# A change to a kernel

A Trainium2 kernel in raw Bass. Each change is traced through the code before it is run; then its result is given, and at the end why.

## The inputs

From the reference program:

~~~python
kernel_name = 'mk_audio_tower_d1_tok_audfeat1024_r4_b6c59b'
~~~

The reference program's inputs, by name, type and shape:

~~~text
x: float32 [8, 750, 256]
L0_attn_bind_key: float32 [256]
L0_attn_unbind_key: float32 [256]
L0_attn_gate: float32 [1]
L0_attn_decay: float32 []
L0_ffn_integration_weight: float32 [256]
L0_ffn_mu: float32 [256]
L0_ffn_router_w1: float32 [256, 64]
L0_ffn_router_b1: float32 [64]
L0_ffn_router_w2: float32 [64, 8]
L0_ffn_router_b2: float32 [8]
L0_ffn_halt_w1: float32 [256, 64]
L0_ffn_halt_b1: float32 [64]
L0_ffn_halt_w2: float32 [64, 1]
L0_ffn_halt_b2: float32 [1]
L0_ffn_expert_w1: float32 [8, 512, 64]
L0_ffn_expert_b1: float32 [8, 64]
L0_ffn_expert_w2: float32 [8, 64, 768]
L0_ffn_expert_b2: float32 [8, 768]
L0_ffn_shared_w1: float32 [512, 64]
L0_ffn_shared_b1: float32 [64]
L0_ffn_shared_w2: float32 [64, 768]
L0_ffn_shared_b2: float32 [768]
L0_ffn_shared_weight: float32 []
L0_ffn_refine_w1: float32 [256, 512]
L0_ffn_refine_b1: float32 [512]
L0_ffn_refine_w2: float32 [512, 256]
L0_ffn_refine_b2: float32 [256]
~~~

## The kernel

This version passes the check below. Parts that the changes do not touch are left out, as marked.

~~~python
import concourse.bass as bass
from concourse import mybir
from contextlib import ExitStack
P = 128
BATCH, SEQ, D = 8, 750, 256
SEG, DIL = 256, 2
NS = -(-SEQ // SEG)
NT = BATCH * NS
TAIL = (SEQ - (NS - 1) * SEG + DIL - 1) // DIL
E, HID, REF = 8, 64, 512
KD = D // P
EC = E * HID // P
PC = EC - 1
ORDER = [1, 2, 3, 4, 5, 6, 0, 7]
REP, NREP = 36, 4
MR = (NREP - 1) * REP + E
BR = 3
LN_EPS = 1e-5
_KEPT = [[("ident", P), ("part", 6), ("decay", 1), ("gate", 1), ("sw", 1), ("b1r", 1),
          ("w2r", E), ("b2r", E), ("mu", D), ("iw", D), ("rb2", D), ("w2h", 1), ("b1e", EC), ("b1s", 1),
          ("rb1", REF // P), ("hb2", 1), ("w1r", KD * HID)],
         [("w1s", 2 * KD * P), ("w1e", 2 * KD * E * HID)],
         [("r1", KD * REF)]]
_STAGED = [[("bind", KD * D), ("unbind", KD * D)],
           [("expand", PC * P), ("ends", 2 * P), ("w2a", 3 * 3 * D), ("w2b", 3 * 3 * D)],
           [("r2", REF // P * D), ("w2e", PC * 3 * D)]]
_ALL = sum(_KEPT + _STAGED, [])
def _columns(groups):
    return sum(n for group in groups for _, n in group)
def _offsets():
    at, out = 0, {}
    for name, n in _ALL:
        out[name] = (at, n)
        at += n
    return out
OFF = _offsets()
NKEPT, NSTAGED = _columns(_KEPT), _columns(_STAGED)
TAN, RB = BR * BR * D, BR * D
NWORK = NS * (TAN + RB) + 2 * BR * D + 2 * BR * D + 2 * D
class Tile:
    def __init__(self, b, s, low=None):
        self.b, self.s = b, s
        self.n = b * NS + s
        self.low = self.n if low is None else low
    def at(self, k):
        q, s = divmod(self.s + k, NS)
        return Tile(self.b + q, s, self.low + k)
    def exists(self):
        return not isinstance(self.n, int) or 0 <= self.n < NT
def passed(eng, sem, tile, back=0, per=1, step=None):
    step = per if step is None else step
    if tile.low - back < 0:
        assert isinstance(tile.n, int)
        return
    eng.wait_ge(sem, (tile.n - back) * per + step)
PARTS = [slice(0, 2), slice(2, PC)]
ENDS = [slice(0, HID), slice(HID, P)]
def audio_layer(nc, x, params, out):
    fp32, f32r, bf16 = mybir.dt.float32, mybir.dt.float32r, mybir.dt.bfloat16
    u32 = mybir.dt.uint32
    ALU, ACT, AX = mybir.AluOpType, mybir.ActivationFunctionType, mybir.AxisListType
    ctx = ExitStack()
    with ctx:
        def sb(name, shape, dt=fp32):
            return ctx.enter_context(nc.sbuf_tensor(name, shape, dt))
        def ps(name, cols):
            return ctx.enter_context(nc.psum_tensor(name, [P, cols], fp32))
        def sem(name):
            return ctx.enter_context(nc.semaphore(name))
        par = sb("par", [P, NKEPT])
        work = sb("work", [P, NWORK])
        def pv(name, rows=P):
            a, n = OFF[name]
            return par[0:rows, a:a + n]
        def staged(name, rows=P):
            a, n = OFF[name]
            return work[0:rows, a - NKEPT:a - NKEPT + n]
# ... lines 78 to 86 left out
        SK = HID + 2
# ... lines 88 to 96 left out
        small = sb("small", [P, 8])
        half, hb2h, dcol, swc, omsw, ebuf = (small[:, i:i + 1] for i in range(6))
        eps_t = sb("eps_t", [P, 1])
        mhalf_t = sb("mhalf_t", [P, 1])
        ib = sb("ib", [P, D])
        tan = [work[:, s * TAN:(s + 1) * TAN].rearrange("p (a j d) -> p a j d", a=BR, j=BR)
               for s in range(NS)]
        w0 = NS * TAN
        rb = [work[:, w0 + s * RB:w0 + (s + 1) * RB].rearrange("p (j d) -> p j d", j=BR)
              for s in range(NS)]
        w0 += NS * RB
        pq = work[:, w0:w0 + 2 * BR * D].rearrange("p (j a d) -> p j a d", j=BR, a=2)
        w0 += 2 * BR * D
        ga = pq.rearrange("p j a d -> p (j a d)")[:, 0:BR * D].rearrange("p (j d) -> p j d", j=BR)
        gw = work[:, w0:w0 + BR * D].rearrange("p (j d) -> p j d", j=BR)
        w0 += BR * D
        sp2 = work[:, w0:w0 + BR * D].rearrange("p (j d) -> p j d", j=BR)
        w0 += BR * D
        acc = work[:, w0:w0 + 2 * D].rearrange("p (a d) -> p a d", a=2)
        assert w0 + 2 * D == NWORK
        spare = work[:, NSTAGED:NSTAGED + 3 * 3 * D]
        assert NSTAGED + 3 * 3 * D <= NWORK
        xa = [sb(f"xa{s}", [P, D]) for s in range(NS)]
# ... lines 120 to 171 left out
        u1 = sb("u1", [P, D])
        t1 = sb("t1", [P, D])
        t2 = sb("t2", [P, D])
        x2 = sb("x2", [P, D])
        x2T = sb("x2T", [P, KD, P])
        rg = sb("rg", [P, REF // P, P])
        rgp = [sb(f"rg_{w}", [P, REF // P, P], f32r) for w in ("hi", "lo")]
        yt = sb("yt", [P, D])
        y = [sb(f"y{s}", [P, D]) for s in range(NS)]
        ctl = [ps("ctl0", 1024), ps("ctl1", 1024)]
        refined = ctl[0][:, 3 * D:4 * D]
        pa = ps("pa", 512)
        pb = ps("pb", 512)
        cd = ps("cd", 1024)
        pc, pd = cd[:, 0:512], cd[:, 512:1024]
        pr = ps("pr", 512) if False else None
        par_in = [sem(f"par_in{i}") for i in range(len(_KEPT))]
        stage_in = [sem(f"stage_in{i}") for i in range(len(_STAGED))]
        x_in = [sem(f"x_in{s}") for s in range(NS)]
        y_out = [sem(f"y_out{s}") for s in range(NS)]
        pad_zero, set_dve, set_act, set_pe, set_pool = (
            sem(n) for n in ("pad_zero", "set_dve", "set_act", "set_pe", "set_pool"))
        dve_link = sem("dve_link")
        (xT_ps, score_ps, eT_ps, att_ps, xnT_ps, retr_ps, xfT_ps, rh_ps, lg_ps, mT_ps, me_ps, s1_ps, e1_ps,
         halt1_ps, u1_ps, x1T_ps, s2_ps, e2_ps, halt2_ps, u2_ps, x2T_ps, rl1_ps, rl2_ps) = (
            sem(n) for n in ("xT_ps score_ps eT_ps att_ps xnT_ps retr_ps xfT_ps rh_ps lg_ps mT_ps me_ps s1_ps "
                             "e1_ps halt1_ps u1_ps x1T_ps s2_ps e2_ps halt2_ps u2_ps x2T_ps rl1_ps rl2_ps").split())
        (xT_sb, ex_sb, eT_sb, xfT_sb, rh_sb, tw_sb, mT_sb, me_sb, s1_sb, e1_sb, th1_sb, u1_sb, x1T_sb, s2_sb,
         e2_sb, th2_sb, u2_sb, x2T_sb, rg_sb, ln1_sb, ln2_sb, gh1_sb, gh2_sb,
         rgh_sb) = (
            sem(n) for n in ("xT_sb ex_sb eT_sb xfT_sb rh_sb tw_sb mT_sb me_sb s1_sb e1_sb th1_sb u1_sb x1T_sb "
                             "s2_sb e2_sb th2_sb u2_sb x2T_sb rg_sb ln1_sb ln2_sb gh1_sb gh2_sb rgh_sb").split())
        (smax_v, mv1_v, xn_v, scan_v, mv2_v, xf_v, dif_v, mask_v, hm1_v, x1_v, hm2_v, abs1_v, abs2_v,
         x2_v, y_v, gl1_v, gl2_v, pq1_v, sl1_v, sl2_v, en1_v, en2_v) = (
            sem(n) for n in ("smax_v mv1_v xn_v scan_v mv2_v xf_v dif_v mask_v hm1_v x1_v hm2_v abs1_v "
                             "abs2_v x2_v y_v gl1_v gl2_v pq1_v sl1_v sl2_v en1_v en2_v").split())
        vpe1_g, rs1_g, hx_g, vpe2_g, rs2_g, u0_g, bs_g, base_g, hl1_g, hl2_g, u1_g, rgl_g = (
            sem(n) for n in "vpe1_g rs1_g hx_g vpe2_g rs2_g u0_g bs_g base_g hl1_g hl2_g u1_g rgl_g".split())
        block = ctx.enter_context(nc.Block())
        def pairs(tile, j, c):
            return mexp[tile.s][:, 0:2 * PC, :].rearrange("p (c j) m -> p j c m", j=2)[:, j, c, :]
        def run(slot):
            for t in range(-2, NT + 3):
                slot(Tile(t // NS, t % NS))
        @block.sync
        def _(sp):
            def load(groups, i, dst, first, done):
                a = _columns(groups[0:i])
                z = a + _columns(groups[i:i + 1])
                sp.dma_start(dst[:, a:z], params[:, first + a:first + z]).then_inc(done[i], 16)
            x_pairs = x.rearrange("(r two) d -> r (two d)", two=DIL)
            load(_STAGED, 0, work, NKEPT, stage_in)
            load(_KEPT, 0, par, 0, par_in)
            for s in range(2):
                sp.dma_start(xa[s][:, :], x_pairs[s * P:(s + 1) * P, 0:D]).then_inc(x_in[s], 16)
            load(_STAGED, 1, work, NKEPT, stage_in)
            load(_STAGED, 2, work, NKEPT, stage_in)
            load(_KEPT, 1, par, 0, par_in)
            load(_KEPT, 2, par, 0, par_in)
            sp.wait_ge(pad_zero, 1)
            def slot(t):
                z, o = t.at(3), t.at(-3)
                if z.exists() and z.low > 1:
                    rows = TAIL if z.s == NS - 1 else P
                    passed(sp, att_ps, z, back=NS)
                    src = x_pairs[bass.ds(z.b * (SEQ // DIL) + z.s * P, rows), 0:D]
                    sp.dma_start(xa[z.s][0:rows, :], src).then_inc(x_in[z.s], 16)
                if o.exists():
                    passed(sp, y_v, o)
                    sp.dma_start(out[bass.ds(o.n * P, P), :], y[o.s][:, :]).then_inc(y_out[o.s], 16)
            run(slot)
            for s in range(NS):
                sp.wait_ge(y_out[s], 16 * BATCH)
        @block.gpsimd
        def _(pool):
            TT = nc.gpsimd.tensor_tensor
# ... lines 248 to 252 left out
            pool.wait_ge(set_pool, 2)
            def mask_lo(tile, j, done, gl_v, read, back):
                passed(pool, gl_v, tile)
                passed(pool, me_sb, tile, per=2, step=j + 1)
                passed(pool, read, tile, back=back, per=BR, step=j + 2)
                for c in PARTS if j == 0 else [slice(0, PC)]:
                    TT(hm[1][:, j, c, :], gl[:, c, :], pairs(tile, j, c), ALU.mult).then_inc(done, 1)
            def slot(t):
                f, n, m, o = t.at(1), t.at(-1), t.at(-2), t.at(-3)
                if t.exists():
                    for j in range(2):
                        mask_lo(t, j, hl1_g, gl1_v, *((u2_ps, 2) if m.exists() else (u1_ps, 1)))
                if o.exists():
                    passed(pool, rgh_sb, o)
                    passed(pool, rl2_ps, o, back=1)
                    TT(rgp[1][:, :, :], rg[:, :, :], rgp[0][:, :, :].bitcast(fp32), ALU.subtract).then_inc(rgl_g, 1)
                if f.exists():
                    passed(pool, mv1_v, f)
                    TT(vpe1[:, :], mv1[:, 1:2], eps_t[:, :], ALU.add).then_inc(vpe1_g, 1)
                    passed(pool, vpe1_g, f)
                    TT(rs1[:, :], vpe1[:, :], mhalf_t[:, :], ALU.pow).then_inc(rs1_g, 1)
                    passed(pool, xn_v, f)
                    passed(pool, mv2_v, f, back=1)
                    TT(hx[:, :], h[:, :], xn[:, :], ALU.add).then_inc(hx_g, 1)
                if m.exists():
                    passed(pool, x1_v, m)
                    passed(pool, x2_v, m, back=1)
                    TT(u1[:, :], x1[m.s][:, :], pv("mu"), ALU.subtract).then_inc(u1_g, 1)
                if t.exists():
                    passed(pool, y_v, t, back=NS)
                    TT(base[t.s][:, :], h2[:, :], xf[t.s][:, :], ALU.add).then_inc(bs_g, 1)
                    passed(pool, bs_g, t)
                    TT(base[t.s][:, :], base[t.s][:, :], ib[:, :], ALU.add).then_inc(base_g, 1)
                if n.exists():
                    after = (u1_ps, -1) if t.exists() else (u2_ps, 1)
                    mask_lo(n, 0, hl2_g, gl2_v, *after)
                if f.exists():
                    passed(pool, mv2_v, f)
                    TT(vpe2[:, :], mv2[:, 1:2], eps_t[:, :], ALU.add).then_inc(vpe2_g, 1)
                    passed(pool, vpe2_g, f)
                    TT(rs2[:, :], vpe2[:, :], mhalf_t[:, :], ALU.pow).then_inc(rs2_g, 1)
                if n.exists():
                    mask_lo(n, 1, hl2_g, gl2_v, *after)
                if f.exists():
                    passed(pool, xf_v, f)
                    passed(pool, x1_v, f, back=NS)
                    TT(u0[f.s][:, :], xf[f.s][:, :], pv("mu"), ALU.subtract).then_inc(u0_g, 1)
                    if f.low == 0:
                        pool.wait_ge(stage_in[2], 16)
                        pool.wait_ge(set_act, 3)
                        for name, w in (("r2", r2), ("w2e", w2e)):
                            flat = [p[:, :, :].rearrange("p c m -> p (c m)") for p in w]
                            last = TT(flat[1], staged(name), flat[0].bitcast(fp32), ALU.subtract)
                        last.then_inc(set_pool, 1)
            run(slot)
        @block.tensor
        def _(pe):
# ... lines 310 to 316 left out
            pe.wait_ge(par_in[0], 16)
            def hidden(dst, rows, w, chunks, rhs, nk, done=None):
                for c in chunks:
                    for q in range(nk):
                        last = mm(dst[0:rows, c * P:(c + 1) * P], w[:, q, c, :], rhs[:, q, :],
                                  start=(q == 0), stop=(q == nk - 1))
                if done is not None:
                    last.then_inc(done, 1)
            def shared_control(dst, sa, sb, done, ncols):
                for a in range(0, ncols, 512):
                    z = min(ncols, a + 512)
                    mm(dst[:, a:z], sa[:, :], w2sa[:, a:z], start=True, stop=False)
                    last = mm(dst[:, a:z], sb[:, :], w2sb[:, a:z], start=False, stop=True)
                last.then_inc(done, 1)
            def expert_control(dst, j, tile, hi_v, end_v, lo_g, done, ncols):
                spans = [(a, min(ncols, a + 512)) for a in range(0, ncols, 512)]
                rows = MR if j == 0 else P
# ... lines 334 to 344 left out
                for a, z in spans:
                    for c in range(PC):
                        if j == 0 and a == 0 and c == PARTS[1].start:
                            passed(pe, lo_g, tile, per=3, step=2)
                        last = mm(dst[:, a:z], hm[1][:, j, c, :], w2e[0][:, c, a:z], start=False,
                                  stop=(c == PC - 1))
                last.then_inc(done, 1)
            def slot(t):
                z, f, n, m, o = t.at(2), t.at(1), t.at(-1), t.at(-2), t.at(-3)
# ... lines 354 to 552 left out
        def _(act):
            AF = nc.scalar.activation
            act.wait_ge(par_in[0], 16)
            AF(dcol, pv("decay"), ACT.Exp, scale=-1.0)
            AF(swc, pv("sw"), ACT.Exp, scale=-1.0).then_inc(set_act, 1)
            def constants():
                AF(identb[:, :], ident, ACT.Copy)
                act.wait_ge(stage_in[1], 16)
                AF(expandb[:, :, :].rearrange("p c m -> p (c m)"), staged("expand", E), ACT.Copy)
                AF(endsb[:, :, :].rearrange("p c m -> p (c m)"), staged("ends", E), ACT.Copy)
                AF(w2b[:, :, :].rearrange("p c m -> p (c m)"), staged("w2b"), ACT.Copy)
                AF(w2a[:, :, :].rearrange("p c m -> p (c m)"), staged("w2a"), ACT.Copy).then_inc(set_act, 1)
            def state(dst, cols, tile, ps_sem, done, read):
                passed(act, ps_sem, tile)
                passed(act, read, tile, back=1)
                AF(dst[:, :, :].rearrange("p k m -> p (k m)"), pc[:, 0:cols], ACT.Copy).then_inc(done, 1)
            def shared_units(tile, s_ps, s_sb, sh, sa, sb, halt_ps, sl_v):
                passed(act, s_ps, tile)
                passed(act, halt_ps, tile, back=1)
                passed(act, sl_v, tile, back=1)
                AF(sh[:, :], pb[:, 0:P], ACT.Gelu, bias=pv("b1s"))
                AF(sa[0:HID, :], pb[0:HID, 0:P], ACT.Gelu, bias=pv("b1s", HID))
                AF(sb[0:HID, :], pb[0:HID, 0:P], ACT.Gelu, bias=pv("b1s", HID)).then_inc(s_sb, 1)
            def expert_units(tile, e_ps, e_sb):
                passed(act, e_ps, tile)
                for c in range(EC):
                    a = OFF["b1e"][0] + c
                    last = AF(ge[:, c, :], pa[:, c * P:(c + 1) * P], ACT.Gelu, bias=par[:, a:a + 1])
                    if c % (EC // 2) == EC // 2 - 1:
                        last.then_inc(e_sb, 1)
            def hi_part(tile, e_sb, gh_sb):
                passed(act, e_sb, tile, per=2)
                AF(gh[:, :, :], ge[:, :, :], ACT.Copy).then_inc(gh_sb, 1)
            def unit(tile, j, done, ps_sem, ctl_t, kinds):
                passed(act, ps_sem, tile, per=BR, step=j + 1)
                AF(tan[tile.s][:, 0:kinds, j, :], ctl_t[:, 0:kinds * D].rearrange("p (a d) -> p a d", a=kinds),
                   ACT.Tanh, scale=0.5)
                AF(rb[tile.s][:, j, :], ctl_t[:, 0:D], ACT.Relu).then_inc(done, 1)
            def slot(t):
                z, f, n, m, o = t.at(2), t.at(1), t.at(-1), t.at(-2), t.at(-3)
                if t.exists():
                    passed(act, en2_v, t, back=NS, per=2)
                    passed(act, hl2_g, t, back=NS, per=3)
                    for i, (lo, hi) in enumerate(((0, 4), (4, 2 * PC + 1))):
                        passed(act, me_ps, t, per=2, step=i + 1)
                        AF(mexp[t.s][:, lo:hi, :].rearrange("p c m -> p (c m)"), cd[:, lo * P:hi * P],
                           ACT.Copy).then_inc(me_sb, 1)
                        if i == 0:
                            hi_part(t, e1_sb, gh1_sb)
                    passed(act, dif_v, t)
                    AF(tw[:, :], dif[:, :], ACT.Tanh, scale=0.5).then_inc(tw_sb, 1)
                    if t.low == 0:
                        act.wait_ge(set_dve, 2)
                        act.wait_ge(set_pool, 3)
                    passed(act, x2_v, t, back=NS)
                    unit(t, 0, u1_sb, u1_ps, ctl[0], 2)
                if f.exists():
                    passed(act, eT_ps, f)
                    passed(act, att_ps, f, back=1)
                    AF(eT[:, :], pc[:, 0:P], ACT.Copy).then_inc(eT_sb, 1)
                    if f.low == 0:
                        constants()
                if t.exists():
                    passed(act, halt1_ps, t)
                    AF(th1[:, t.s:t.s + 1], pb[:, 0:1], ACT.Tanh, scale=0.5, bias=hb2h).then_inc(th1_sb, 1)
                if o.exists():
                    passed(act, rl1_ps, o)
                    passed(act, rgl_g, o, back=1)
                    for c in range(REF // P):
                        a = OFF["rb1"][0] + c
                        last = AF(rg[:, c, :], ctl[1][:, 512 + c * P:512 + (c + 1) * P], ACT.Gelu,
                                  bias=par[:, a:a + 1])
                    last.then_inc(rg_sb, 1)
                    passed(act, rg_sb, o)
                    passed(act, rl2_ps, o, back=1)
                    AF(rgp[0][:, :, :], rg[:, :, :], ACT.Copy).then_inc(rgh_sb, 1)
                if t.exists():
                    unit(t, 1, u1_sb, u1_ps, ctl[1], 2)
                if t.exists():
                    unit(t, 2, u1_sb, u1_ps, ctl[0], 2)
                if n.exists():
                    state(x1T, 2 * D, n, x1T_ps, x1T_sb, e2_ps)
                if z.exists():
                    passed(act, xT_ps, z)
                    AF(xT[:, :, :].rearrange("p k m -> p (k m)"), pc[:, 0:D], ACT.Copy).then_inc(xT_sb, 1)
                if n.exists():
                    shared_units(n, s2_ps, s2_sb, sh2, sa2, sb2, halt2_ps, sl2_v)
                    if t.exists():
                        passed(act, hm1_v, t, per=3)
                        passed(act, gl1_v, t)
                    else:
                        passed(act, hm2_v, n, back=1, per=3)
                        passed(act, gl2_v, n, back=1)
                    expert_units(n, e2_ps, e2_sb)
                    hi_part(n, e2_sb, gh2_sb)
                    passed(act, pq1_v, n)
                    unit(n, 0, u2_sb, u2_ps, ctl[1], 3)
                nc.scalar.preload_act_table_set("natural_log_exp_and_others")
                if m.exists():
                    passed(act, abs2_v, m)
                    AF(tan[m.s][:, 0, :, :], tan[m.s][:, 0, :, :], ACT.Ln, scale=0.5, bias=half).then_inc(ln2_sb, 1)
                if t.exists():
                    passed(act, abs1_v, t)
                    AF(tan[t.s][:, 0, :, :], tan[t.s][:, 0, :, :], ACT.Ln, scale=0.5, bias=half).then_inc(ln1_sb, 1)
                if z.exists():
                    passed(act, smax_v, z)
                    passed(act, eT_ps, z, back=1)
                    AF(ex[:, :], sc[:, :], ACT.Exp, bias=nmx[:, z.s:z.s + 1],
                       accum_out=esum[:, z.s:z.s + 1]).then_inc(ex_sb, 1)
                nc.scalar.preload_act_table_set("gelu_and_others")
                if f.exists() and f.low == 0:
                    act.wait_ge(stage_in[2], 16)
                    AF(r2[0][:, :, :].rearrange("p c m -> p (c m)"), staged("r2"), ACT.Copy)
                    AF(w2e[0][:, :, :].rearrange("p c m -> p (c m)"), staged("w2e"), ACT.Copy).then_inc(set_act, 1)
                if n.exists():
                    passed(act, halt2_ps, n)
                    AF(th2[:, n.s:n.s + 1], pb[:, 0:1], ACT.Tanh, scale=0.5, bias=hb2h).then_inc(th2_sb, 1)
                    unit(n, 1, u2_sb, u2_ps, ctl[0], 3)
                if f.exists():
                    state(xfT, D, f, xfT_ps, xfT_sb, e1_ps)
                if f.exists():
                    passed(act, rh_ps, f)
                    AF(rh[:, :], pd[0:HID, 0:P], ACT.Gelu, bias=pv("b1r", HID)).then_inc(rh_sb, 1)
                if m.exists():
                    state(x2T, D, m, x2T_ps, x2T_sb, rl1_ps)
                if n.exists():
                    unit(n, 2, u2_sb, u2_ps, ctl[1], 3)
                if f.exists():
                    shared_units(f, s1_ps, s1_sb, sh1, sa1, sb1, halt1_ps, sl1_v)
                if f.exists():
                    passed(act, mT_ps, f)
                    passed(act, u2_ps, f, back=NS, per=BR)
                    AF(end[f.s][0:MR, :, 1, :], pc[0:MR, 0:2 * P].rearrange("p (j m) -> p j m", j=2), ACT.Copy)
                    AF(maskT[:, :, :].rearrange("p j m -> p (j m)"), pc[0:E, 0:2 * P], ACT.Copy).then_inc(mT_sb, 1)
                    if n.exists():
                        passed(act, hm2_v, n, per=3)
# ... lines 689 to 695 left out
        def _(dve):
            V = nc.vector
            links = [0]
            def link(ins):
                links[0] += 1
                ins.then_inc(dve_link, 1)
                dve.wait_ge(dve_link, links[0])
# ... lines 703 to 713 left out
            link(V.tensor_scalar(decays[:, :], decays[:, :], dcol, None, ALU.mult))
            link(V.tensor_scalar(swc, swc, 1.0, None, ALU.add))
            link(V.reciprocal(swc, swc))
            link(V.tensor_scalar(omsw, swc, -1.0, 1.0, ALU.mult, ALU.add))
            for s in range(NS):
                link(V.tensor_copy(w3[s][:, 0:1], swc))
            link(V.tensor_scalar(hb2h, pv("hb2"), 0.5, None, ALU.mult))
            for s in (sb1, sb2):
                V.tensor_copy(s[HID:SK, :], ones[HID:SK, :])
            dve.wait_ge(set_pe, 1)
            V.tensor_scalar(mix[:, :, :].rearrange("p k m -> p (k m)"), pa[:, :], pv("gate"), None,
                            ALU.mult).then_inc(set_dve, 1)
            part = [par[:, OFF["part"][0] + i:OFF["part"][0] + i + 1] for i in range(6)]
            def split_shared():
                dve.wait_ge(set_act, 2)
                low = spare.rearrange("p (k m) -> p k m", k=3)
                link(V.tensor_tensor(spare, staged("w2b"), w2b[:, :, :].rearrange("p k m -> p (k m)").bitcast(fp32),
                                     ALU.subtract))
                for k in range(3):
                    last = V.tensor_scalar(low[:, k, :], low[:, k, :], part[3 + k], None, ALU.mult)
                link(last)
                for k in range(3):
                    last = V.scalar_tensor_tensor(w2b[:, k, :], w2b[:, k, :].bitcast(fp32), part[k], low[:, k, :],
                                                  ALU.mult, ALU.add)
                last.then_inc(set_dve, 1)
            def shared_lo(tile, s_sb, sh, sa, done):
                passed(dve, s_sb, tile)
                V.tensor_tensor(sa[HID:P, :], sh[0:HID, :], sa[0:HID, :].bitcast(fp32), ALU.subtract).then_inc(done, 1)
            def magnitude(tile, u_sb, done):
                passed(dve, u_sb, tile, per=BR)
                bits = tan[tile.s][:, 0, :, :].bitcast(u32)
                V.tensor_scalar(bits, bits, 0x7FFFFFFF, None, ALU.bitwise_and).then_inc(done, 1)
            def mask_hi(tile, j, e_sb, done, read, back):
                passed(dve, read, tile, back=back, per=BR, step=j + 2)
                for i, c in enumerate(PARTS if j == 0 else [slice(0, PC)]):
                    passed(dve, me_sb, tile, per=2, step=i + j + 1)
                    passed(dve, e_sb, tile, per=2, step=i + j + 1)
                    ins = V.tensor_tensor(hm[0][:, j, c, :], ge[:, c, :], pairs(tile, j, c), ALU.mult)
                    if i + j == 0:
                        ins.then_inc(done, 1)
                r = ENDS[j]
                twice = [HID, 2, P]
                V.tensor_tensor(end[tile.s][r, j, :, :], ge[r, PC:EC, :].to_broadcast(twice),
                                mexp[tile.s][r, 2 * PC:2 * PC + 1, :].to_broadcast(twice), ALU.mult).then_inc(done, 1)
            def end_lo(tile, gl_v, done):
                passed(dve, gl_v, tile)
                for j in range(2):
                    r = ENDS[j]
                    V.tensor_tensor(end[tile.s][ENDS[1 - j], j, 0, :], gl[r, PC, :], mexp[tile.s][r, 2 * PC, :],
                                    ALU.mult).then_inc(done, 1)
            def part_lo(tile, gh_sb, gl_v, read, back):
                passed(dve, gh_sb, tile)
                passed(dve, read, tile, back=back, per=3)
                V.tensor_tensor(gl[:, :, :], ge[:, :, :], gh[:, :, :].bitcast(fp32), ALU.subtract).then_inc(gl_v, 1)
            def output(o):
                passed(dve, rl2_ps, o)
                link(V.tensor_tensor(yt[:, :], refined, pv("iw"), ALU.mult))
                passed(dve, base_g, o)
                if o.b > 0:
                    dve.wait_ge(y_out[o.s], 16 * o.b)
                V.tensor_tensor(y[o.s][:, :], yt[:, :], base[o.s][:, :], ALU.add).then_inc(y_v, 1)
            def slot(t):
                z, f, n, m, o = t.at(2), t.at(1), t.at(-1), t.at(-2), t.at(-3)
                if m.exists() and not n.exists():
                    magnitude(m, u2_sb, abs2_v)
                if t.exists():
                    last_ps, last_g, back = (u2_ps, hl2_g, 2) if m.exists() else (u1_ps, hl1_g, 1)
                    mask_hi(t, 0, e1_sb, hm1_v, last_ps, back)
                    part_lo(t, gh1_sb, gl1_v, last_g, back)
                    mask_hi(t, 1, e1_sb, hm1_v, last_ps, back)
                    end_lo(t, gl1_v, en1_v)
                if n.exists():
                    passed(dve, pq1_v, n)
                    link(V.tensor_scalar(acc[:, :, :], pq[:, 0, :, :], w3[n.s][:, 0:1], None, ALU.mult))
                    for j in range(1, BR):
                        link(V.scalar_tensor_tensor(acc[:, :, :], pq[:, j, :, :], w3[n.s][:, j:j + 1], acc[:, :, :],
                                                    ALU.mult, ALU.add))
                    passed(dve, th1_sb, n)
                    link(V.tensor_scalar(nh[:, :], th1[:, n.s:n.s + 1], -0.5, -0.5, ALU.mult, ALU.add))
                    passed(dve, u0_g, n)
                    link(V.tensor_scalar(t1[:, :], u0[n.s][:, :], nh[:, :], None, ALU.mult))
                    V.tensor_tensor(v1[n.s][:, :], acc[:, 0, :], t1[:, :], ALU.mult)
                    link(V.tensor_tensor(t2[:, :], acc[:, 1, :], t1[:, :], ALU.mult))
                    V.scalar_tensor_tensor(x1[n.s][:, :], t2[:, :], 0.05, xf[n.s][:, :], ALU.mult,
                                           ALU.add).then_inc(x1_v, 1)
                if t.exists():
                    passed(dve, tw_sb, t)
                    V.tensor_scalar(w3[t.s][:, 1:2], tw[:, :], 0.5, 0.5, ALU.mult, ALU.add)
                    link(V.tensor_scalar(w3[t.s][:, 2:3], tw[:, :], -0.5, 0.5, ALU.mult, ALU.add))
                    link(V.tensor_scalar(w3[t.s][:, 1:3], w3[t.s][:, 1:3], omsw, None, ALU.mult))
                if f.exists():
                    passed(dve, ex_sb, f)
                    link(V.reciprocal(rinv[:, :], esum[:, f.s:f.s + 1]))
                    passed(dve, att_ps, f)
                    passed(dve, hx_g, f, back=1)
                    link(V.tensor_scalar(h[:, :], pd[:, 0:D], rinv[:, :], None, ALU.mult))
                    link(V.bn_stats(st[:, :], h[:, :]))
                    passed(dve, rs1_g, f, back=1)
                    V.bn_aggr(mv1[:, :], st[:, :]).then_inc(mv1_v, 1)
                if m.exists() and n.exists():
                    magnitude(m, u2_sb, abs2_v)
                if f.exists():
                    passed(dve, rs1_g, f)
                    passed(dve, mv1_v, f)
                    passed(dve, xnT_ps, f, back=1)
                    V.tensor_scalar(xn[:, :], h[:, :], mv1[:, 0:1], rs1[:, :], ALU.subtract,
                                    ALU.mult).then_inc(xn_v, 1)
                if m.exists():
                    for j in range(BR):
                        last = V.tensor_scalar(gw[:, j, :], tan[m.s][:, 1, j, :], 1.0, w3[m.s][:, j:j + 1],
                                               ALU.add, ALU.mult)
                    link(last)
                if t.exists():
                    magnitude(t, u1_sb, abs1_v)
                if o.exists() and n.exists():
                    output(o)
                if z.exists():
                    passed(dve, score_ps, z)
                    passed(dve, ex_sb, z, back=1)
                    link(V.tensor_scalar(sc[:, :], pd[:, 0:P], float(D) ** -0.5, None, ALU.mult, ALU.max,
                                         accum_out=smx[:, z.s:z.s + 1]))
                    V.tensor_scalar(nmx[:, z.s:z.s + 1], smx[:, z.s:z.s + 1], -1.0, None,
                                    ALU.mult).then_inc(smax_v, 1)
                if n.exists():
                    shared_lo(n, s2_sb, sh2, sa2, sl2_v)
                if f.exists():
                    passed(dve, xnT_ps, f)
                    for q in range(KD):
                        carry = 0.0 if f.s == 0 else holo[f.s - 1][:, q, P - 1:P]
                        if f.s and q == 0:
                            passed(dve, scan_v, f, back=1)
                        last = V.tensor_tensor_scan(holo[f.s][:, q, :], decays[:, :], pc[:, q * P:(q + 1) * P], carry,
                                                    ALU.mult, ALU.add)
                    last.then_inc(scan_v, 1)
                if m.exists():
                    link(V.scalar_tensor_tensor(ga[:, :, :], tan[m.s][:, 2, :, :], 1.0, gw[:, :, :], ALU.add, ALU.mult))
                    link(V.tensor_tensor(t1[:, :], ga[:, 0, :], ga[:, 1, :], ALU.add))
                if n.exists():
                    if t.exists():
                        mask_hi(n, 0, e2_sb, hm2_v, u1_ps, -1)
                        part_lo(n, gh2_sb, gl2_v, hl1_g, -1)
                        mask_hi(n, 1, e2_sb, hm2_v, u1_ps, -1)
                    else:
                        mask_hi(n, 0, e2_sb, hm2_v, u2_ps, 1)
                        part_lo(n, gh2_sb, gl2_v, hl2_g, 1)
                        mask_hi(n, 1, e2_sb, hm2_v, u2_ps, 1)
                    end_lo(n, gl2_v, en2_v)
                if f.exists():
                    passed(dve, retr_ps, f)
                    passed(dve, hx_g, f)
                    passed(dve, base_g, f, back=1)
                    link(V.tensor_tensor(h2[:, :], pd[:, 0:D], hx[:, :], ALU.add))
                    link(V.bn_stats(st[:, :], h2[:, :]))
                    V.bn_aggr(mv2[:, :], st[:, :]).then_inc(mv2_v, 1)
                if m.exists():
                    link(V.tensor_tensor(t1[:, :], t1[:, :], ga[:, 2, :], ALU.add))
                    link(V.scalar_tensor_tensor(t1[:, :], t1[:, :], 0.5, v1[m.s][:, :], ALU.mult, ALU.mult))
                if f.exists():
                    passed(dve, rs2_g, f)
                    passed(dve, mv2_v, f)
                    V.tensor_scalar(xf[f.s][:, :], h2[:, :], mv2[:, 0:1], rs2[:, :], ALU.subtract,
                                    ALU.mult).then_inc(xf_v, 1)
                    if f.low == 0:
                        split_shared()
                if m.exists():
                    passed(dve, ln2_sb, m)
                    link(V.tensor_tensor(sp2[:, :, :], rb[m.s][:, :, :], tan[m.s][:, 0, :, :], ALU.subtract))
                    link(V.tensor_tensor(sp2[:, :, :], sp2[:, :, :], gw[:, :, :], ALU.mult))
                    passed(dve, th2_sb, m)
                    V.tensor_scalar(h2c[:, :], th2[:, m.s:m.s + 1], 0.025, 0.025, ALU.mult, ALU.add)
                    link(V.tensor_tensor(t2[:, :], sp2[:, 0, :], sp2[:, 1, :], ALU.add))
                    link(V.tensor_tensor(t2[:, :], t2[:, :], sp2[:, 2, :], ALU.add))
                    passed(dve, u1_g, m)
                    link(V.tensor_tensor(t2[:, :], t2[:, :], u1[:, :], ALU.mult))
                    link(V.tensor_tensor(t1[:, :], t1[:, :], t2[:, :], ALU.subtract))
                    passed(dve, x2T_ps, m, back=1)
                    V.scalar_tensor_tensor(x2[:, :], t1[:, :], h2c[:, :], x1[m.s][:, :], ALU.mult,
                                           ALU.add).then_inc(x2_v, 1)
                if o.exists() and not n.exists():
                    output(o)
                if f.exists():
# ... lines 895 to 897 left out
                    second = top[:, 1:2]
                    V.tensor_scalar(over[:, :], lg[:, :], second, None, ALU.is_gt)
                    V.tensor_scalar(tied[:, :], lg[:, :], second, None, ALU.is_equal)
                    link(V.tensor_scalar(need[:, :], top[:, 0:1], second, 1.0, ALU.is_equal, ALU.add))
                    link(V.tensor_tensor_scan(count[:, :], ones[:, 0:E], tied[:, :], 0.0, ALU.mult, ALU.add))
# ... lines 903 to 907 left out
                    for j in range(2):
                        last = V.scalar_tensor_tensor(
                            mask[:, j, :].rearrange("p (r m) -> p r m", r=NREP)[:, :, 0:E],
                            place[:, :].unsqueeze(1).to_broadcast(copies), float(j + 1),
                            chosen[:, :].unsqueeze(1).to_broadcast(copies), ALU.is_equal, ALU.mult)
                    last.then_inc(mask_v, 1)
                    link(V.scalar_tensor_tensor(side[:, :], place[:, :], 1.5, chosen[:, :], ALU.subtract, ALU.mult))
                    passed(dve, tw_sb, f, back=1)
                    V.scalar_tensor_tensor(side[:, :], lg[:, :], -2.0, side[:, :], ALU.mult, ALU.mult,
                                           accum_out=dif[:, :]).then_inc(dif_v, 1)
                    shared_lo(f, s1_sb, sh1, sa1, sl1_v)
                if t.exists():
                    passed(dve, ln1_sb, t)
                    sp = pq[:, :, 0, :]
                    link(V.tensor_tensor(sp, rb[t.s][:, :, :], tan[t.s][:, 0, :, :], ALU.subtract))
                    V.scalar_tensor_tensor(pq[:, :, 1, :], tan[t.s][:, 1, :, :], 1.0, sp, ALU.add,
                                           ALU.mult).then_inc(pq1_v, 1)
            run(slot)
def _pack(i):
    import numpy as np
    a = {n: np.zeros((P, w), np.float32) for n, w in _ALL}
    a["ident"][:] = np.eye(P)
    for k, e in enumerate(ORDER[0:2 * PC]):
        a["expand"][e, k * HID:(k + 1) * HID] = 1
    for j in range(2):
        a["ends"][ORDER[2 * PC + j], j * P + j * HID:j * P + (j + 1) * HID] = 1
    raised = np.zeros((P, 3), np.float32)
    raised[HID, 0] = 1
    raised[2 * REP:2 * REP + E, 1] = 1
    raised[0:E, 2] = 1
    a["part"][:] = np.concatenate([raised, 1 - raised], axis=1)
    turn = (-(np.arange(D)[:, None] + np.arange(D)[None, :])) % D
    for name, key in (("bind", "L0_attn_bind_key"), ("unbind", "L0_attn_unbind_key")):
        a[name][:] = i[key][turn].reshape(KD, P, D).transpose(1, 0, 2).reshape(P, KD * D)
    a["decay"][:] = i["L0_attn_decay"]
    a["gate"][:] = i["L0_attn_gate"]
    f = {k[len("L0_ffn_"):]: v for k, v in i.items() if k.startswith("L0_ffn_")}
    a["sw"][:] = f["shared_weight"]
    chunks = lambda w: w.reshape(-1, P, w.shape[1]).transpose(1, 0, 2)
    a["w1r"][:] = chunks(f["router_w1"]).reshape(P, -1)
    a["b1r"][0:HID, 0] = f["router_b1"]
    a["w2r"][0:HID] = f["router_w2"]
    a["b2r"][:] = f["router_b2"]
    a["mu"][:] = f["mu"]
    a["iw"][:] = f["integration_weight"]
    a["rb2"][:] = f["refine_b2"]
    w1 = f["expert_w1"][ORDER].transpose(1, 0, 2).reshape(2 * D, E * HID)
    a["w1e"][:] = chunks(w1).reshape(P, -1)
    s = a["w1s"].reshape(P, 2 * KD, P)
    s[:, :, 0:HID] = chunks(f["shared_w1"])
    s[:, 0:KD, HID:P] = chunks(f["halt_w1"])
    order = np.r_[D:3 * D, 0:D]
    w2, b2 = f["expert_w2"][:, :, order], f["expert_b2"][:, order]
    a["w2e"][:] = chunks(w2[ORDER[0:2 * PC]].reshape(2 * PC * HID, 3 * D)).reshape(P, -1)
    twice = lambda w: np.tile(w, (P // HID, 1))
    a["w2a"][:] = np.concatenate([twice(w) for w in (f["shared_w2"][:, order], w2[ORDER[-2]], w2[ORDER[-1]])], axis=1)
    w2b = a["w2b"].reshape(P, 3, 3 * D)
    w2b[0:HID, 0] = f["shared_w2"][:, order]
    w2b[HID:HID + 2, 0] = f["shared_b2"][order]
    w2b[0:HID, 1] = w2[ORDER[-2]]
    w2b[HID:P, 2] = w2[ORDER[-1]]
    for r in range(2):
        w2b[(2 + r) * REP:(2 + r) * REP + E, 1] = b2
        w2b[r * REP:r * REP + E, 2] = b2
    a["w2h"][HID:P] = f["halt_w2"]
    a["r1"][:] = chunks(f["refine_w1"]).reshape(P, -1)
    a["r2"][:] = chunks(f["refine_w2"]).reshape(P, -1)
    a["b1e"][:] = f["expert_b1"][ORDER].reshape(EC, P).T
    a["b1s"][:, 0] = np.r_[f["shared_b1"], f["halt_b1"]]
    a["rb1"][:] = f["refine_b1"].reshape(REF // P, P).T
    a["hb2"][:] = f["halt_b2"]
    return np.concatenate([a[n] for n, _ in _ALL], axis=1)
def kernel(**inputs):
# ... lines 981 to 987 left out
    args = [nc.dram_tensor(n, a.shape, _mybir.dt.from_np(a.dtype), kind="ExternalInput").ap()
            for n, a in arrays.items()]
    out = nc.dram_tensor("out_dram", (NT * P, D), _mybir.dt.float32, kind="ExternalOutput").ap()
# ... lines 991 to 994 left out
~~~

## The check

Each version is built for the chip and then run in the instruction-level simulator with its race detector on. The run must end, and the outputs must be finite and agree with the reference within bounds. A version can fail by a data race, a semaphore race, a deadlock, NaN or inf, wrong values, a read of memory that it has not written, or a refusal by the build. The simulator fills memory that was never written with NaN and refuses most reads of bytes that still belong to an earlier tile. The race detector takes semaphore waits and drains, with what follows from them, as order. Queue order serves between TensorE's matmuls and transposes, except in the row-tile case below; on another engine it does not order a compute instruction's write after an earlier compute instruction's read, whatever the distance. It also counts as data races, when nothing orders them, two engines on one PSUM bank and 32-partition quadrant, reads included; two matmuls from different row tiles of one tiling mode into one bank and quadrant; and two Pool instructions in which different Q7 cores both read or both write the same 16 partitions, the cores being counted from each operand's start partition. A wait on an engine's compute instruction covers its earlier compute instructions. Most reads of SBUF or PSUM bytes last written under another tensor's name are refused, padding included.

## Change 1, to the kernel above

~~~diff
--- before.py
+++ after.py
@@ -107,7 +107,6 @@
         w0 += NS * RB
         pq = work[:, w0:w0 + 2 * BR * D].rearrange("p (j a d) -> p j a d", j=BR, a=2)
         w0 += 2 * BR * D
-        ga = pq.rearrange("p j a d -> p (j a d)")[:, 0:BR * D].rearrange("p (j d) -> p j d", j=BR)
         gw = work[:, w0:w0 + BR * D].rearrange("p (j d) -> p j d", j=BR)
         w0 += BR * D
         sp2 = work[:, w0:w0 + BR * D].rearrange("p (j d) -> p j d", j=BR)
@@ -197,14 +196,14 @@
             sem(n) for n in ("xT_ps score_ps eT_ps att_ps xnT_ps retr_ps xfT_ps rh_ps lg_ps mT_ps me_ps s1_ps "
                              "e1_ps halt1_ps u1_ps x1T_ps s2_ps e2_ps halt2_ps u2_ps x2T_ps rl1_ps rl2_ps").split())
         (xT_sb, ex_sb, eT_sb, xfT_sb, rh_sb, tw_sb, mT_sb, me_sb, s1_sb, e1_sb, th1_sb, u1_sb, x1T_sb, s2_sb,
-         e2_sb, th2_sb, u2_sb, x2T_sb, rg_sb, ln1_sb, ln2_sb, gh1_sb, gh2_sb,
+         e2_sb, th2_sb, u2_sb, x2T_sb, rg_sb, sp1_sb, sp2_sb, gh1_sb, gh2_sb,
          rgh_sb) = (
             sem(n) for n in ("xT_sb ex_sb eT_sb xfT_sb rh_sb tw_sb mT_sb me_sb s1_sb e1_sb th1_sb u1_sb x1T_sb "
-                             "s2_sb e2_sb th2_sb u2_sb x2T_sb rg_sb ln1_sb ln2_sb gh1_sb gh2_sb rgh_sb").split())
-        (smax_v, mv1_v, xn_v, scan_v, mv2_v, xf_v, dif_v, mask_v, hm1_v, x1_v, hm2_v, abs1_v, abs2_v,
+                             "s2_sb e2_sb th2_sb u2_sb x2T_sb rg_sb sp1_sb sp2_sb gh1_sb gh2_sb rgh_sb").split())
+        (smax_v, mv1_v, xn_v, scan_v, mv2_v, xf_v, dif_v, mask_v, hm1_v, x1_v, hm2_v,
          x2_v, y_v, gl1_v, gl2_v, pq1_v, sl1_v, sl2_v, en1_v, en2_v) = (
-            sem(n) for n in ("smax_v mv1_v xn_v scan_v mv2_v xf_v dif_v mask_v hm1_v x1_v hm2_v abs1_v "
-                             "abs2_v x2_v y_v gl1_v gl2_v pq1_v sl1_v sl2_v en1_v en2_v").split())
+            sem(n) for n in ("smax_v mv1_v xn_v scan_v mv2_v xf_v dif_v mask_v hm1_v x1_v hm2_v "
+                             "x2_v y_v gl1_v gl2_v pq1_v sl1_v sl2_v en1_v en2_v").split())
         vpe1_g, rs1_g, hx_g, vpe2_g, rs2_g, u0_g, bs_g, base_g, hl1_g, hl2_g, u1_g, rgl_g = (
             sem(n) for n in "vpe1_g rs1_g hx_g vpe2_g rs2_g u0_g bs_g base_g hl1_g hl2_g u1_g rgl_g".split())
         block = ctx.enter_context(nc.Block())
@@ -585,9 +584,9 @@
                 AF(gh[:, :, :], ge[:, :, :], ACT.Copy).then_inc(gh_sb, 1)
             def unit(tile, j, done, ps_sem, ctl_t, kinds):
                 passed(act, ps_sem, tile, per=BR, step=j + 1)
-                AF(tan[tile.s][:, 0:kinds, j, :], ctl_t[:, 0:kinds * D].rearrange("p (a d) -> p a d", a=kinds),
-                   ACT.Tanh, scale=0.5)
-                AF(rb[tile.s][:, j, :], ctl_t[:, 0:D], ACT.Relu).then_inc(done, 1)
+                AF(tan[tile.s][:, 1:kinds, j, :],
+                   ctl_t[:, D:kinds * D].rearrange("p (a d) -> p a d", a=kinds - 1), ACT.Tanh, scale=0.5)
+                AF(rb[tile.s][:, j, :], ctl_t[:, 0:D], ACT.Copy).then_inc(done, 1)
             def slot(t):
                 z, f, n, m, o = t.at(2), t.at(1), t.at(-1), t.at(-2), t.at(-3)
                 if t.exists():
@@ -647,13 +646,15 @@
                     hi_part(n, e2_sb, gh2_sb)
                     passed(act, pq1_v, n)
                     unit(n, 0, u2_sb, u2_ps, ctl[1], 3)
-                nc.scalar.preload_act_table_set("natural_log_exp_and_others")
+                nc.scalar.preload_act_table_set("softplus")
                 if m.exists():
-                    passed(act, abs2_v, m)
-                    AF(tan[m.s][:, 0, :, :], tan[m.s][:, 0, :, :], ACT.Ln, scale=0.5, bias=half).then_inc(ln2_sb, 1)
-                if t.exists():
-                    passed(act, abs1_v, t)
-                    AF(tan[t.s][:, 0, :, :], tan[t.s][:, 0, :, :], ACT.Ln, scale=0.5, bias=half).then_inc(ln1_sb, 1)
+                    passed(act, u2_sb, m, per=BR)
+                    AF(rb[m.s][:, :, :], rb[m.s][:, :, :], ACT.Softplus).then_inc(sp2_sb, 1)
+                if t.exists():
+                    passed(act, u1_sb, t, per=BR)
+                    passed(act, x1_v, t, back=1)
+                    AF(pq[:, :, 0, :], rb[t.s][:, :, :], ACT.Softplus).then_inc(sp1_sb, 1)
+                nc.scalar.preload_act_table_set("exp_and_others")
                 if z.exists():
                     passed(act, smax_v, z)
                     passed(act, eT_ps, z, back=1)
@@ -739,10 +740,6 @@
             def shared_lo(tile, s_sb, sh, sa, done):
                 passed(dve, s_sb, tile)
                 V.tensor_tensor(sa[HID:P, :], sh[0:HID, :], sa[0:HID, :].bitcast(fp32), ALU.subtract).then_inc(done, 1)
-            def magnitude(tile, u_sb, done):
-                passed(dve, u_sb, tile, per=BR)
-                bits = tan[tile.s][:, 0, :, :].bitcast(u32)
-                V.tensor_scalar(bits, bits, 0x7FFFFFFF, None, ALU.bitwise_and).then_inc(done, 1)
             def mask_hi(tile, j, e_sb, done, read, back):
                 passed(dve, read, tile, back=back, per=BR, step=j + 2)
                 for i, c in enumerate(PARTS if j == 0 else [slice(0, PC)]):
@@ -774,8 +771,6 @@
                 V.tensor_tensor(y[o.s][:, :], yt[:, :], base[o.s][:, :], ALU.add).then_inc(y_v, 1)
             def slot(t):
                 z, f, n, m, o = t.at(2), t.at(1), t.at(-1), t.at(-2), t.at(-3)
-                if m.exists() and not n.exists():
-                    magnitude(m, u2_sb, abs2_v)
                 if t.exists():
                     last_ps, last_g, back = (u2_ps, hl2_g, 2) if m.exists() else (u1_ps, hl1_g, 1)
                     mask_hi(t, 0, e1_sb, hm1_v, last_ps, back)
@@ -810,8 +805,6 @@
                     link(V.bn_stats(st[:, :], h[:, :]))
                     passed(dve, rs1_g, f, back=1)
                     V.bn_aggr(mv1[:, :], st[:, :]).then_inc(mv1_v, 1)
-                if m.exists() and n.exists():
-                    magnitude(m, u2_sb, abs2_v)
                 if f.exists():
                     passed(dve, rs1_g, f)
                     passed(dve, mv1_v, f)
@@ -823,8 +816,6 @@
                         last = V.tensor_scalar(gw[:, j, :], tan[m.s][:, 1, j, :], 1.0, w3[m.s][:, j:j + 1],
                                                ALU.add, ALU.mult)
                     link(last)
-                if t.exists():
-                    magnitude(t, u1_sb, abs1_v)
                 if o.exists() and n.exists():
                     output(o)
                 if z.exists():
@@ -846,8 +837,8 @@
                                                     ALU.mult, ALU.add)
                     last.then_inc(scan_v, 1)
                 if m.exists():
-                    link(V.scalar_tensor_tensor(ga[:, :, :], tan[m.s][:, 2, :, :], 1.0, gw[:, :, :], ALU.add, ALU.mult))
-                    link(V.tensor_tensor(t1[:, :], ga[:, 0, :], ga[:, 1, :], ALU.add))
+                    link(V.scalar_tensor_tensor(tan[m.s][:, 0, :, :], tan[m.s][:, 2, :, :], 1.0, gw[:, :, :], ALU.add, ALU.mult))
+                    link(V.tensor_tensor(t1[:, :], tan[m.s][:, 0, 0, :], tan[m.s][:, 0, 1, :], ALU.add))
                 if n.exists():
                     if t.exists():
                         mask_hi(n, 0, e2_sb, hm2_v, u1_ps, -1)
@@ -866,7 +857,7 @@
                     link(V.bn_stats(st[:, :], h2[:, :]))
                     V.bn_aggr(mv2[:, :], st[:, :]).then_inc(mv2_v, 1)
                 if m.exists():
-                    link(V.tensor_tensor(t1[:, :], t1[:, :], ga[:, 2, :], ALU.add))
+                    link(V.tensor_tensor(t1[:, :], t1[:, :], tan[m.s][:, 0, 2, :], ALU.add))
                     link(V.scalar_tensor_tensor(t1[:, :], t1[:, :], 0.5, v1[m.s][:, :], ALU.mult, ALU.mult))
                 if f.exists():
                     passed(dve, rs2_g, f)
@@ -876,9 +867,8 @@
                     if f.low == 0:
                         split_shared()
                 if m.exists():
-                    passed(dve, ln2_sb, m)
-                    link(V.tensor_tensor(sp2[:, :, :], rb[m.s][:, :, :], tan[m.s][:, 0, :, :], ALU.subtract))
-                    link(V.tensor_tensor(sp2[:, :, :], sp2[:, :, :], gw[:, :, :], ALU.mult))
+                    passed(dve, sp2_sb, m)
+                    link(V.tensor_tensor(sp2[:, :, :], rb[m.s][:, :, :], gw[:, :, :], ALU.mult))
                     passed(dve, th2_sb, m)
                     V.tensor_scalar(h2c[:, :], th2[:, m.s:m.s + 1], 0.025, 0.025, ALU.mult, ALU.add)
                     link(V.tensor_tensor(t2[:, :], sp2[:, 0, :], sp2[:, 1, :], ALU.add))
@@ -917,10 +907,8 @@
                                            accum_out=dif[:, :]).then_inc(dif_v, 1)
                     shared_lo(f, s1_sb, sh1, sa1, sl1_v)
                 if t.exists():
-                    passed(dve, ln1_sb, t)
-                    sp = pq[:, :, 0, :]
-                    link(V.tensor_tensor(sp, rb[t.s][:, :, :], tan[t.s][:, 0, :, :], ALU.subtract))
-                    V.scalar_tensor_tensor(pq[:, :, 1, :], tan[t.s][:, 1, :, :], 1.0, sp, ALU.add,
+                    passed(dve, sp1_sb, t)
+                    V.scalar_tensor_tensor(pq[:, :, 1, :], tan[t.s][:, 1, :, :], 1.0, pq[:, :, 0, :], ALU.add,
                                            ALU.mult).then_inc(pq1_v, 1)
             run(slot)
 def _pack(i):
~~~

### Trace

1. The hunks, in order.
- `ga` (a view of `pq`) is dropped.
- Semaphores: `ln1_sb/ln2_sb` become `sp1_sb/sp2_sb`; `abs1_v/abs2_v` go.
- `unit`: Tanh covers kinds 1 and up only; `rb` gets a plain Copy of `ctl_t[:, 0:D]`.
- ACT slot: table preload names change; Softplus runs in place on `rb[m.s]` and from `rb[t.s]` into `pq[:, :, 0, :]`, the latter with a new wait on `x1_v`.
- DVE: `magnitude` and its three calls go.
- DVE m block: the `ga` product is now stored in `tan[m.s][:, 0]`.
- DVE m block: `sp2` is `rb * gw` after `sp2_sb`.
- DVE t block: `pq[:, :, 1, :]` is built from `pq[:, :, 0, :]` after `sp1_sb`.

2. Arithmetic. The old form was relu(x) - ln(0.5·|tanh(x/2)| + 0.5), which is relu(x) + ln(1 + e^-|x|), that is softplus(x). The new Copy then Softplus gives the same quantity. For `kinds=2` the source `ctl_t[:, D:2*D]` rearranged with a=1 matches `tan[..][:, 1:2, j, :]`; for `kinds=3` it is 512 columns with a=2. Shapes agree. The Trainium skill does not list a Softplus set ("ScalarE: Activation LUTs" names only some sets), so the name passed to `preload_act_table_set` cannot be settled from there. Gelu after the `exp_and_others` preload is another set, and the same page says a back-end pass puts a load before every activation that needs one.

3. Does the earlier write to `pq` meet a reader? `AF(pq[:, :, 0, :], ...)` in slot t follows `passed(act, x1_v, t, back=1)`, value n_t. At t=5 that is 5, met by tile 4. DVE reads `pq` for tile 4 in the linked `acc` chain, before the `x1_v` increment of tile 4. At t=0, `low - back` is -1 and there is no wait, nor any earlier reader. The old `ga` use of these bytes is gone. The write is ordered. No cycle either: `x1_v` of tile 4 needs `pq1_v` and `th1_sb` of tile 4, both from slot 4, and `u0_g` of tile 4.

4. Does `pq`, at work columns 9216 to 10751, overlap staging? NSTAGED is 1024 + 5248 + 3328 = 9600, so it overlaps both the staged tail and `spare`. Before `unit(t, 0, ...)` with `t.low == 0`, ACT executes `act.wait_ge(set_dve, 2)` and `act.wait_ge(set_pool, 3)`, which follow `split_shared` and the Pool low parts. Those two waits precede the Softplus.

5. `rb` reuse. Softplus of tile t reads `rb[t.s]`; one slot later `unit(n, 0, u2_sb, ...)` overwrites it on the same queue, which alone would not order write after read. `passed(act, pq1_v, n)` stands in front, and DVE reaches that increment after `passed(dve, sp1_sb, t)`. For the in-place one, `passed(act, u2_sb, m, per=BR)` precedes it and DVE reads after `sp2_sb`. The next overwrite by tile m+3 waits on `x2_v` with `back=NS`, which follows the `sp2` product. All ordered.

6. `tan[m.s][:, 0]`. No ACT instruction writes kind 0 any more. DVE writes all three j, linked, then reads j 0 and 1, and then j 2, linked. Its first write is in slot 2, long after the staging reads ordered in step 4. Nothing is read unwritten.

7. The removed `magnitude` held `passed(dve, u_sb, tile, per=BR)`. Which DVE reads relied on it? For u1: `tan[t.s][:, 1]` in the last block, now behind `sp1_sb`, whose instruction follows ACT's `u1_sb` wait. For u2: the `gw` loop, `V.tensor_scalar(gw[:, j, :], tan[m.s][:, 1, j, :], 1.0, ...)`, and after it the read of `tan[m.s][:, 2]`. `sp2_sb` is waited for only later, in front of the `sp2` product, so it does not cover them. Is there another cover?

8. Middle trip, slot 10: m=8. ACT wrote tile 8 with `unit(n, 2, u2_sb, ...)` late in slot 9. DVE in slot 10 begins with `mask_hi(10, ...)`, waiting on `me_sb` ≥ 21, incremented by ACT in slot 10 after everything of slot 9. A wait on an engine's compute instruction covers its earlier compute instructions, so the `gw` read of tile 8 is ordered. The same holds for every slot from 2 to 23, where `t.exists()`.

9. Slot 24: t=24 does not exist, n=23, m=22, f and z absent. The writes of tile 22 at j=1 and j=2 are ACT's `unit(n, 1, ...)` and `unit(n, 2, ...)` in slot 23. DVE's waits that could cover them are these:
- End of slot 23: `sp1_sb` of tile 23, incremented in ACT slot 23 before the `halt2_ps` wait and both of those units.
- Slot 24 n block: `pq1_v` 23 is DVE's own; `th1_sb` 23 is from ACT slot 23, earlier still; `u0_g` 23 is Pool work of slot 22.
- The t, f and z blocks are skipped. `output(21)` comes after the `gw` loop, and so do `mask_hi(23, ...)` and `sp2_sb`.

So no printed wait lies between ACT's write of `tan[1][:, 1, 1:3, :]` (22 mod 3 = 1) and DVE's `gw` read. Before the change, `if m.exists() and n.exists(): magnitude(m, u2_sb, abs2_v)` waited for `u2_sb` ≥ 69 there.

10. Could the omitted DVE lines supply it? Those inside `slot` sit in the `f.exists()` block, which does not run for t=23 or 24; the others are setup. Could another engine carry the order? The DVE waits just listed lead only to earlier ACT or Pool points, so none reaches the end of ACT slot 23.

11. Slot 25: t and n absent, m=23. The first DVE action is the `gw` loop on `tan[2][:, 1]`. ACT writes tile 23 at j=1 and j=2 late in slot 24, after `sp2_sb` of tile 22 and after `th2_sb` of tile 23. DVE's last waits in slot 24 are `sp2_sb` 22, `th2_sb` 22 and `u1_g` 22; `u2_ps` at 22·3+2 and `e2_sb` 23 are no later in ACT's order than its `unit(23, 0, ...)`. The deleted `if m.exists() and not n.exists(): magnitude(...)` was the cover. This is the same fault a second time, here followed by an unordered read of kind 2.

12. Remaining places. `u32` and `half` become unused, harmlessly. No waiter on `abs*_v` or `ln*_sb` remains in the printed code, so no hang follows. Stale bytes in the raced region would be finite u1 Tanh results for kind 1, so NaN is not the first sign there.

13. Weighing. The missing order in slots 24 and 25 rests on absent waits, not on timing, so the detector should report it. The lesser doubt is whether the build accepts the Softplus function and the set name. The forecast is a data race between ACT's u2 Tanh writes into `tan[m.s]` and DVE's `gw` reads in the two drain slots.

Verdict before the run: it fails with a data race (chance of passing: 6 in 100).

### Result

The version failed with a data race.

~~~text
RaceCondition: Single-core race (core 0)
READ(work) without proper synchronization with prior op WRITE(work) which is Activation instruction #1146, but this READ is only synchronized with Activation instructions through #1144.
Prior Instruction I-8600 : ACT Activation wait:S[u2_ps]>=68 out=[dt.float32@work_set+3328:[[12800, 128], [768, 2], [1, 256]]] in=[dt.float32@ctl0_set+256:[[1024, 128], [1, 512]], 0, 0.5, 0] func=ActivationFunctionType.Tanh 
Current Instruction I-12457 : DVE TensorScalarPtr out=[dt.float32@work_set+11008:[[12800, 128], [1, 256]]] in=[dt.float32@work_set+3328:[[12800, 128], [1, 256]], 1, dt.float32@w31_set+1:[[3, 128], [1, 1]]] op0=AluOpType.add reverse0=False op1=AluOpType.mult reverse1=False apply_transpose=False is_tensor_scalar_addr=False is_scalar_tensor_tensor=False is_tensor_tensor_scan=False negate_second_output=False 
~~~

## Trying a fix

Step 9 found this: `u2_ps` >= 68 is 22·3 + 2, ACT instruction #1146; `work` +3328 is `tan[1][:, 1, 1, :]`, and DVE's output at +11008 is `gw[:, 1, :]`. The new read needs `u2_sb` of tile m. Step 11's slot 25 needs it too.

~~~diff
--- before.py
+++ after.py
@@ -813,4 +813,5 @@
                                     ALU.mult).then_inc(xn_v, 1)
                 if m.exists():
+                    passed(dve, u2_sb, m, per=BR)
                     for j in range(BR):
                         last = V.tensor_scalar(gw[:, j, :], tan[m.s][:, 1, j, :], 1.0, w3[m.s][:, j:j + 1],
~~~

The wait asks for 3·(m + 1), which is 69 in slot 24 and 72 in slot 25, so all three units of tile m precede the `gw` loop and the later read of kind 2. The original `magnitude` waited for the same counts slightly earlier, so no new cycle or semaphore race should arise. The remaining risk is a later fault or a Softplus value outside the bounds, since the first run stopped before the comparison. Chance of passing: 88 in 100.

The patched version passed the check.

The passing run bears out the missing `u2_sb` wait and shows no fault behind it. The patched version was not run on a chip. The added line cures both drain slots and keeps the Softplus rewrite. In slots 2 to 23 it repeats order that step 8 found. "The new read" in the try's text is false: the `gw` loop stood in the kernel before the change, and only its cover was removed.

## Why change 1 failed

The rule is in the message and in the Trainium skill's "Trainium Architecture — The Big Picture": engines run independently, and unsynced access to one memory is a real hazard. Before the change, `magnitude(m, u2_sb, abs2_v)` carried the wait for all three units of tile m, and it protected the later DVE reads of kinds 1 and 2 as well as its own. A chip could therefore read stale tanh values (not run).

The trace in hindsight. The forecast was right. Step 9 decided it: it found the last cover at `sp1_sb` of tile 23, before "both of those units", and the lost threshold 69. Both recount.

Step 1 is loose: "table preload names change"; one name is replaced and an `exp_and_others` preload is added, while the `gelu_and_others` preload stays, which step 2 leaves out. Step 11's list of waits is incomplete. `u2_ps` at 22·3+2 is a true wait of `mask_hi(23, 0, ...)`, but `mask_hi(23, 1, ...)` also waits for 22·3 + 3 = 69, and `part_lo` waits for `gh2_sb` of tile 23, which ACT raises before `unit(23, 0, ...)`. Its "last waits in slot 24" also leave out `passed(dve, x2T_ps, m, back=1)`, which comes after `u1_g` and asks only for tile 21. Its finding stands, and the patched version's wait covers that second place too. Steps 10 and 12 lean on left-out lines. The doubt about Softplus and its set name is settled for build and simulator by the patched version, which passed.

To carry over. When a change deletes a step that waits for another engine, list every later access that its wait covered, and test each in every kind of slot, among them the drain slots, where guarded blocks and their incidental waits no longer run.
